# Finer FFN splitting for the second-to-last sequence, with low parts shared between Pool and Vector, tail reordering, and PE warm-up matmuls

A Trainium2 kernel in raw Bass, reviewed for correctness before it was run.

## The reference

~~~python
import numpy as np
import jax
import jax.numpy as jnp
def _softmax(x, axis=-1):
    return jax.nn.softmax(x, axis=axis)
def _gelu(x):
    return jax.nn.gelu(x, approximate=True)
def _silu(x):
    return jax.nn.silu(x)
def _sigmoid(x):
    return jax.nn.sigmoid(x)
def _layernorm(x, axis=-1, eps=1e-05):
    m = jnp.mean(x, axis=axis, keepdims=True)
    v = jnp.var(x, axis=axis, keepdims=True)
    return (x - m) / jnp.sqrt(v + eps)
def _scatter_add(tgt, idx, src, axis=0):
    return tgt.at[idx].add(src)
def _segment_sum(src, seg, n):
    return jax.ops.segment_sum(src, seg, n)
kernel_name = 'mk_audio_tower_d1_tok_audfeat1024_r4_1b0c00'
def setup_inputs(seed: int=0):
    np.random.seed(seed)
    _w = jnp.asarray
    def _rec_inputs():
        import jax
        import jax.numpy as jnp
        _rk = jax.random.key(seed)
        x = -0.000124254 + 0.999853 * jax.random.normal(jax.random.fold_in(_rk, 1), (16, 375, 256), jnp.float32)
        return x
    x = _rec_inputs()
    def _L0_tok_setup():
        import jax, jax.numpy as jnp
        import numpy as np
        CONTEXT = (-3, 0, 3)
        SUBSAMPLING = 1
        FEAT_DIM = 256
        OUT_DIM = 256
        key = jax.random.key(seed)
        k1, k2, k3 = jax.random.split(key, 3)
        mb, t = (32, 250)
        x = jax.random.normal(k1, (mb, t, FEAT_DIM), dtype=jnp.float32)
        in_dim = FEAT_DIM * len(CONTEXT)
        scale = 1.0 / np.sqrt(in_dim)
        W = jax.random.uniform(k2, (OUT_DIM, in_dim), dtype=jnp.float32, minval=-scale, maxval=scale)
        b = jax.random.uniform(k3, (OUT_DIM,), dtype=jnp.float32, minval=-scale, maxval=scale)
        return {'input': x, 'W': W, 'b': b}
    _L0_tok_all = _L0_tok_setup()
    _L0_tok_in = {k: v for k, v in _L0_tok_all.items() if k in ('W', 'b')}
    del _L0_tok_all
    def _L0_attn_setup():
        import jax, jax.numpy as jnp
        import numpy as np
        DIM = 256
        HID = 384
        K = 4
        N, T = (4, 1024)
        def _mk_forget_base(h, a=0.001, b=0.1, lo=-4.323, hi=-9.0):
            x = np.log(np.expm1(np.linspace(a, b, h, dtype=np.float64)))
            x = (x - x.min()) / (x.max() - x.min())
            x = x * abs(hi - lo) + hi
            return jnp.asarray(x, dtype=jnp.float32)
        key = jax.random.key(seed)
        ks = jax.random.split(key, 6)
        x = jax.random.normal(ks[0], (N, T, DIM), jnp.float32)
        Wi = jax.random.normal(ks[1], (2 * HID, DIM), jnp.float32) * DIM ** (-0.5)
        conv_w = jax.random.normal(ks[2], (HID, 1, K), jnp.float32) * K ** (-0.5)
        conv_b = jax.random.normal(ks[3], (HID,), jnp.float32) * 0.01
        Wg = jax.random.normal(ks[4], (2 * HID, HID), jnp.float32) * HID ** (-0.5)
        bg = jnp.zeros((2 * HID,), jnp.float32)
        forget_base = _mk_forget_base(HID)
        Wo = jax.random.normal(ks[5], (DIM, HID), jnp.float32) * HID ** (-0.5)
        return {'x': x, 'Wi': Wi, 'conv_w': conv_w, 'conv_b': conv_b, 'Wg': Wg, 'bg': bg, 'forget_base': forget_base, 'Wo': Wo}
    _L0_attn_all = _L0_attn_setup()
    _L0_attn_in = {k: v for k, v in _L0_attn_all.items() if k in ('Wi', 'conv_w', 'conv_b', 'Wg', 'bg', 'forget_base', 'Wo')}
    del _L0_attn_all
    def _L0_ffn_setup():
        import jax, jax.numpy as jnp
        import numpy as np
        def _binarize(w):
            alpha = jax.lax.stop_gradient(jnp.mean(jnp.abs(w), axis=1, keepdims=True))
            bw = alpha * jnp.sign(w)
            return w + jax.lax.stop_gradient(bw - w)
        key = jax.random.key(seed)
        k1, k2, k3, k4, k5 = jax.random.split(key, 5)
        D, H = (256, 1024)
        x = jax.random.normal(k1, (64, 196, D), dtype=jnp.float32)
        w1 = jax.random.normal(k2, (H, D), dtype=jnp.float32) * 0.02
        b1 = jax.random.normal(k3, (H,), dtype=jnp.float32) * 0.02
        w2 = jax.random.normal(k4, (D, H), dtype=jnp.float32) * 0.02
        b2 = jax.random.normal(k5, (D,), dtype=jnp.float32) * 0.02
        return {'x': x, 'w1': w1, 'b1': b1, 'w2': w2, 'b2': b2}
    _L0_ffn_all = _L0_ffn_setup()
    _L0_ffn_in = {k: v for k, v in _L0_ffn_all.items() if k in ('w1', 'b1', 'w2', 'b2')}
    del _L0_ffn_all
    return {'x': x, 'L0_tok_W': _L0_tok_in['W'], 'L0_tok_b': _L0_tok_in['b'], 'L0_attn_Wi': _L0_attn_in['Wi'], 'L0_attn_conv_w': _L0_attn_in['conv_w'], 'L0_attn_conv_b': _L0_attn_in['conv_b'], 'L0_attn_Wg': _L0_attn_in['Wg'], 'L0_attn_bg': _L0_attn_in['bg'], 'L0_attn_forget_base': _L0_attn_in['forget_base'], 'L0_attn_Wo': _L0_attn_in['Wo'], 'L0_ffn_w1': _L0_ffn_in['w1'], 'L0_ffn_b1': _L0_ffn_in['b1'], 'L0_ffn_w2': _L0_ffn_in['w2'], 'L0_ffn_b2': _L0_ffn_in['b2']}
def reference(x, L0_tok_W, L0_tok_b, L0_attn_Wi, L0_attn_conv_w, L0_attn_conv_b, L0_attn_Wg, L0_attn_bg, L0_attn_forget_base, L0_attn_Wo, L0_ffn_w1, L0_ffn_b1, L0_ffn_w2, L0_ffn_b2):
    import jax
    import jax.numpy as jnp
    def _L0_tok_ref(input, W, b):
        import jax, jax.numpy as jnp
        import numpy as np
        CONTEXT = (-3, 0, 3)
        SUBSAMPLING = 1
        FEAT_DIM = 256
        OUT_DIM = 256
        mb, t, d = input.shape
        offsets = [c - CONTEXT[0] for c in CONTEXT]
        width = CONTEXT[-1] - CONTEXT[0]
        t_out = (t - width - 1) // SUBSAMPLING + 1
        x = jnp.concatenate([input[:, o:o + (t_out - 1) * SUBSAMPLING + 1:SUBSAMPLING, :] for o in offsets], axis=-1)
        return jnp.einsum('btd,od->bto', x, W) + b
    def _L0_attn_ref(x, Wi, conv_w, conv_b, Wg, bg, forget_base, Wo):
        import jax, jax.numpy as jnp
        import numpy as np
        DIM = 256
        HID = 384
        K = 4
        N, T = (4, 1024)
        def _mk_forget_base(h, a=0.001, b=0.1, lo=-4.323, hi=-9.0):
            x = np.log(np.expm1(np.linspace(a, b, h, dtype=np.float64)))
            x = (x - x.min()) / (x.max() - x.min())
            x = x * abs(hi - lo) + hi
            return jnp.asarray(x, dtype=jnp.float32)
        gi = jnp.einsum('ntc,hc->nth', x, Wi)
        gate, u = jnp.split(gi, 2, axis=-1)
        u = jax.lax.conv_general_dilated(u.transpose(0, 2, 1), conv_w, window_strides=(1,), padding=[(K - 1, 0)], dimension_numbers=('NCH', 'OIH', 'NCH'), feature_group_count=HID) + conv_b[None, :, None]
        u = u.transpose(0, 2, 1)
        fg = jnp.einsum('nth,gh->ntg', u, Wg) + bg
        forget, inp = jnp.split(fg, 2, axis=-1)
        alpha = jnp.exp(-8.0 * jax.nn.softplus(forget_base) * jax.nn.sigmoid(forget))
        beta = jnp.sqrt(1.0 - alpha ** 2 + 1e-06)
        xt = beta * jax.nn.sigmoid(inp) * u
        def step(h, ax):
            a, xx = ax
            h = a * h + xx
            return (h, h)
        _, h = jax.lax.scan(step, jnp.zeros((x.shape[0], HID), x.dtype), (alpha.transpose(1, 0, 2), xt.transpose(1, 0, 2)))
        h = h.transpose(1, 0, 2)
        return jnp.einsum('nth,ch->ntc', jax.nn.gelu(gate, approximate=False) * h, Wo)
    def _L0_ffn_ref(x, w1, b1, w2, b2):
        import jax, jax.numpy as jnp
        import numpy as np
        def _binarize(w):
            alpha = jax.lax.stop_gradient(jnp.mean(jnp.abs(w), axis=1, keepdims=True))
            bw = alpha * jnp.sign(w)
            return w + jax.lax.stop_gradient(bw - w)
        bw1 = _binarize(w1)
        h = jnp.einsum('bsd,hd->bsh', x, bw1) + b1
        h = jax.nn.gelu(h, approximate=False)
        bw2 = _binarize(w2)
        out = jnp.einsum('bsh,dh->bsd', h, bw2) + b2
        return out
    h = _L0_tok_ref(x, L0_tok_W, L0_tok_b)
    h = h + _L0_attn_ref(_layernorm(h, axis=-1), L0_attn_Wi, L0_attn_conv_w, L0_attn_conv_b, L0_attn_Wg, L0_attn_bg, L0_attn_forget_base, L0_attn_Wo)
    h = h + _L0_ffn_ref(_layernorm(h, axis=-1), L0_ffn_w1, L0_ffn_b1, L0_ffn_w2, L0_ffn_b2)
    return h
_drawn_inputs = setup_inputs
def setup_inputs(seed=0):
    import zlib
    import numpy as np
    out = dict(_drawn_inputs(seed))
    spreads = {'L0_attn_bg': (0.0, 0.348)}
    factors = {'L0_ffn_b1': 7.313}
    for name, (base, spread) in spreads.items():
        noise = np.random.default_rng([zlib.crc32(name.encode()), seed]).standard_normal(out[name].shape)
        drawn = base * np.exp(spread * noise) if base else spread * noise
        out[name] = jnp.asarray(drawn.astype(out[name].dtype))
    for name, factor in factors.items():
        out[name] = (out[name] * factor).astype(out[name].dtype)
    return out
~~~

## The kernel before

This version passed the check below.

Parts that the change does not touch are left out, as marked.

~~~python
from contextlib import ExitStack
import concourse.bass as bass
from concourse import mybir
ALU = mybir.AluOpType
ACT = mybir.ActivationFunctionType
F32 = mybir.dt.float32
F32R = mybir.dt.float32r
P = 128
NSEQ = 16
T_IN = 375
DIM = 256
SHIFTS = (0, 3, 6)
T = T_IN - SHIFTS[-1]
TP = T + 1
TT = 123
NT = T // TT
KX = DIM // P
HID = 384
KH = HID // P
FF = 1024
KF = FF // P
PART = ((0, 6), (6, 8))
LAST_PART = ((0, 2), (2, 4), (4, 6), (6, 8))
TAPS = 4
NJ = len(SHIFTS) * KX
LN_EPS = 1e-5
BETA_EPS = 1e-6
GATE_C = -8.0
S_CONVW, S_CONVB, S_BG, S_BASE, S_B1 = 0, 12, 15, 21, 24
S_COLS = 32
SP_STEPS = 20
BANK_FG = (7, 0, 1, 5, 6, 4)
BANK_FG_FIRST = (5, 6, 7, 0, 1, 4)
BANK_T2 = (2, 3)
BANK_TOK = (7, 0, 1)
BANK_E = (5, 6, 4, 2, 3, 1, 5, 6)
BANK_T1 = (7, 0)
BANK_T1_FIRST = (5, 6)
BANK_T1_SECOND = (2, 3)
BANK_ALPHA = (2, 3)
BANK_E_NEXT_LAST = (7, 0, 1, 2, 3, 5, 6, 4)
BANK_ATT_LAST = (7, 0, 1)
BANK_T2_LAST = (7, 0)
BANK_E_LAST = (6, 4, 1, 2, 3, 5, 6, 4)
BANK_FFN_LAST = {-2: (2, 3, 5), -1: (7, 0, 1)}
BANK_U = (7, 0, 1)
BANK_GATE = (2, 3, 4)
GATE_ORDER = (2, 0, 1)
BANK_ATT = (5, 6, 4)
BANK_FFN = 2
def need(eng, sem, value):
    if isinstance(value, int) and value <= 0:
        return
    eng.wait_ge(sem, value)
def parts(n):
    return LAST_PART if at(n, NSEQ - 1) else PART
def fg_banks(n):
    return BANK_FG_FIRST if at(n, 0) or at(n, 1) else BANK_FG
def e_banks(n):
    return BANK_E_NEXT_LAST if at(n, NSEQ - 2) else BANK_E_LAST if at(n, NSEQ - 1) else BANK_E
def at(i, k):
    return isinstance(i, int) and i == k
def tower(nc, xT, wtokT, wiT, wgT, woT, w1T, w2T, params, rows, out):
    with ExitStack() as ctx:
        def sb(name, shape, dt=F32):
            return ctx.enter_context(nc.sbuf_tensor(name, shape, dt))
        def sem(name):
            return ctx.enter_context(nc.semaphore(name))
        ps = ctx.enter_context(nc.psum_tensor("ps", [P, 8, 512], F32))
# ... lines 70 to 83 left out
        ident = sb("ident", [P, P])
        ones = sb("ones", [P, P])
        mhalf = sb("mhalf", [P, NT])
        ln_bias = sb("ln_bias", [P, 1])
# ... lines 88 to 92 left out
        ffn_s = sb("ffn_s", [P, NT, DIM])
        xn1, xn2 = sb("xn1", [P, NT, DIM]), sb("xn2", [P, NT, DIM])
        stats = [sb(f"stats{j}", [P, NT, 6]) for j in (0, 1)]
        moment = [sb(f"moment{j}", [P, NT, 5]) for j in (0, 1)]
# ... lines 97 to 111 left out
        stage_c = g[:, :, :].rearrange("p a b -> p (a b)")[:, 0:KH * 2 * HID]
        g_h, g_l = sb("g_h", [P, KF, T], F32R), sb("g_l", [P, KF, T], F32R)
        in_x = [sem("in_x0"), sem("in_x1")]
        in_tok = [sem("in_tok0"), sem("in_tok1")]
        in_wi, in_wg, in_wo = sem("in_wi"), sem("in_wg"), sem("in_wo")
        in_w1, in_w2, in_par, in_row = sem("in_w1"), sem("in_w2"), sem("in_par"), sem("in_row")
        out_stored = [sem("out_stored0"), sem("out_stored1")]
        consts_ready, ident_zero, ident_ready, pads_ready = (
            sem("consts_ready"), sem("ident_zero"), sem("ident_ready"), sem("pads_ready"))
        w_hi, w_lo, wg_lo = sem("w_hi"), sem("w_lo"), sem("wg_lo")
        sp_step, sp_exp = sem("sp_step"), sem("sp_exp")
        sign_part, signs_ready, w2_step = sem("sign_part"), sem("signs_ready"), sem("w2_step")
        g_hi_last = sem("g_hi_last")
        folded = sem("folded")
        abs_ready, alpha_sum, alpha_ready = sem("abs_ready"), sem("alpha_sum"), sem("alpha_ready")
        x_hi, x_split = sem("x_hi"), sem("x_split")
        tok_done, h_ready = sem("tok_done"), sem("h_ready")
        bn_ready = [sem("bn_ready1"), sem("bn_ready2")]
        sums_ready, terms_ready = [sem("sums1"), sem("sums2")], [sem("terms1"), sem("terms2")]
        veps_ready, rstd_ready = [sem("veps1"), sem("veps2")], [sem("rstd1"), sem("rstd2")]
        xn1_ready, t1_done, xa_hi, xa_lo = sem("xn1_ready"), sem("t1_done"), sem("xa_hi"), sem("xa_lo")
        gi_done = sem("gi_done")
        tap0_ready, taps, u_hi, u_lo = sem("tap0_ready"), sem("taps"), sem("u_hi"), sem("u_lo")
        gate_ready = sem("gate_ready")
        fg_done, tanh_ready = sem("fg_done"), sem("tanh_ready")
# ... lines 137 to 140 left out
        att_done, h2_ready = sem("att_done"), sem("h2_ready")
        xn2_ready, t2_done, xb_hi, xb_lo = sem("xn2_ready"), sem("t2_done"), sem("xb_hi"), sem("xb_lo")
        ff1_done, g_ready, g_hi, g_lo = sem("ff1_done"), sem("g_ready"), sem("g_hi"), sem("g_lo")
        ffn_done, ffn_scaled, outb_ready, out_ready = (
            sem("ffn_done"), sem("ffn_scaled"), sem("outb_ready"), sem("out_ready"))
        def raw(a):
            return a.bitcast(F32)
        def steps(eng, body):
            for i in (0, 1):
# ... lines 150 to 199 left out
        def _(pool):
            pool.memset(ident[:, :], 0.0).then_inc(ident_zero, 1)
            pool.memset(ones[:, :], 1.0).then_inc(consts_ready, 1)
            pool.memset(mhalf[:, :], -0.5).then_inc(consts_ready, 1)
            pool.memset(ln_bias[:, :], 0.25 * (1.0 + BETA_EPS)).then_inc(consts_ready, 1)
            for padded in (xa_h, xa_l, xb_h, xb_l):
                pool.memset(raw(padded[:, :, T:TP]), 0.0).then_inc(pads_ready, 1)
            pool.wait_ge(ident_zero, 1)
            pool.affine_select(out=ident[:, :], in_=ident[:, :], compare_op=ALU.not_equal, fill=1.0, base=0,
                               pattern=[[-1, P]], channel_multiplier=1).then_inc(ident_ready, 1)
            pool.wait_ge(consts_ready, 3)
            def split_x(n, p):
                pool.wait_ge(x_hi, n + 1)
                hi, lo = (x1_h, x1_l) if at(n, 1) else (x_h[:, :, :], x_l[:, :, :])
                pool.tensor_tensor(lo, x_raw[:, p], raw(hi), ALU.subtract).then_inc(x_split, 1)
            def rsqrt(n, which):
                pool.wait_ge(veps_ready[which], n + 1)
# ... lines 217 to 230 left out
            def w2_signs():
                flat_sign = w2_sign[:, :, :].rearrange("p a b -> p (a b)")
                positive = g_h[:, :, :].rearrange("p a b -> p (a b)")[:, 0:KF * DIM]
                pool.wait_ge(in_w2, 16)
                pool.tensor_scalar(flat_sign, stage_b[:, :], 0.0, None, ALU.is_lt).then_inc(w2_step, 1)
                pool.tensor_scalar(positive, stage_b[:, :], 0.0, None, ALU.is_gt).then_inc(w2_step, 1)
                pool.wait_ge(w2_step, 2)
                pool.tensor_tensor(flat_sign, raw(positive), raw(flat_sign), ALU.subtract).then_inc(w2_step, 1)
                pool.wait_ge(w2_step, 3)
                pool.tensor_tensor(stage_b[:, :], stage_b[:, :], raw(flat_sign), ALU.mult).then_inc(w2_step, 1)
                pool.wait_ge(w2_step, 4)
            def fold_w2():
                half = KF * DIM // 2
                for k in range(3):
                    pool.tensor_tensor(stage_b[:, 0:half], stage_b[:, 0:half], stage_b[:, half:2 * half],
                                       ALU.add).then_inc(folded, 1)
                    pool.wait_ge(folded, k + 1)
                    half //= 2
            def fold_w1():
                pool.wait_ge(abs_ready, 1)
                pool.tensor_tensor(stage_a[:, 0:FF], stage_a[:, 0:FF], stage_a[:, FF:2 * FF],
                                   ALU.add).then_inc(folded, 1)
            def body(i, p):
                if at(i, 1):
                    residual(0, 0)
                if exists(i + 1) and not at(i, 0):
                    rsqrt(i + 1, 0)
                if exists(i + 2):
                    split_x(i + 2, p)
                if not at(i, 0):
                    residual(i, p)
                if exists(i - 1):
                    finish(i - 1, 1 - p)
            def finish(n, p):
                pool.wait_ge(outb_ready, n + 1)
                pool.wait_ge(ffn_scaled, n + 1)
                pool.tensor_tensor(outb[0:TT, p], outb[0:TT, p], ffn_s[0:TT], ALU.add).then_inc(out_ready, 1)
            def wg_low(k):
                pool.wait_ge(w_hi, 4)
                pool.tensor_tensor(wg_l[:, k], stage_c[:, k * 2 * HID:(k + 1) * 2 * HID], raw(wg_h[:, k]),
                                   ALU.subtract).then_inc(wg_lo, 1)
            split_x(0, 0)
            split_x(1, 1)
# ... lines 274 to 278 left out
            for padded in (u_h, u_l):
                pool.memset(raw(padded[:, :, T:TP]), 0.0).then_inc(pads_ready, 1)
            rsqrt(1, 0)
            w2_signs()
# ... lines 283 to 287 left out
        def _(act):
# ... lines 289 to 310 left out
            hi_part(wg_h[:, :, :].rearrange("p a b -> p (a b)"), stage_c[:, :], in_wg)
            def xa_parts(n, banks):
                for c in range(KX):
                    act.wait_ge(t1_done, 2 * n + c + 1)
                    if c == 0:
                        need(act, gi_done, 6 * n)
                    act.activation(xa_h[:, c, 0:T], ps[:, banks[c], 0:T], ACT.Copy).then_inc(xa_hi, 1)
            def last_tap(n, chunks=range(KH)):
                for c in chunks:
# ... lines 320 to 326 left out
            def gate_gelu(n, p, chunks=GATE_ORDER):
                act.wait_ge(gi_done, 6 * n + 2 * KH)
                need(act, y_ready, n - 1)
                for c in chunks:
                    act.activation(gate[:, p, c], ps[:, BANK_GATE[c], 0:T], ACT.Gelu).then_inc(gate_ready, 1)
            def u_parts(n, chunks=range(KH)):
                need(act, fg_done, 6 * n)
                for c in chunks:
                    act.wait_ge(taps, 9 * n + 3 * (c + 1) if at(n, 0) or at(n, 1) else 9 * n + 6 + c + 1)
                    act.activation(u_h[:, c, 0:T], uc[:, c], ACT.Copy).then_inc(u_hi, 1)
            def gates_tanh(n, ms=range(2 * KH)):
                for m in ms:
# ... lines 339 to 344 left out
                    act.activation(dst, ps[:, fg_banks(n)[m], 0:T], ACT.Tanh, scale=0.5,
                                   bias=half_bg[:, m:m + 1]).then_inc(tanh_ready, 1)
            def xb_parts(n, banks=BANK_T2):
                for c in range(KX):
                    act.wait_ge(t2_done, 2 * n + c + 1)
                    if c == 0:
                        need(act, ff1_done, 8 * n)
                    act.activation(xb_h[:, c, 0:T], ps[:, banks[c], 0:T], ACT.Copy).then_inc(xb_hi, 1)
            def decays(n):
                act.preload_act_table_set("natural_log_exp_and_others")
# ... lines 355 to 362 left out
                if at(n, NSEQ - 1):
                    xb_parts(n - 1)
                else:
                    act.wait_ge(decay_ready, 3 * n + 3)
                    need(act, xt_ready, n)
                    act.activation(beta[:, :, :], decay[:, :, :], ACT.Square).then_inc(sq_ready, 1)
                if at(n, 0):
                    u_parts(1, range(2, 3))
                act.wait_ge(sq_ready, n + 1)
                act.activation(beta[:, :, :], beta[:, :, :], ACT.Ln, scale=-0.25,
                               bias=ln_bias[:, 0:1]).then_inc(ln_ready, 1)
                act.wait_ge(ln_ready, n + 1)
                act.activation(beta[:, :, :], beta[:, :, :], ACT.Exp, scale=0.5).then_inc(beta_ready, 1)
            def ffn_gelu(n, half, chunks=None):
                for c in chunks or range(*parts(n)[half]):
                    act.wait_ge(ff1_done, 8 * n + c + 1)
                    if c == parts(n)[half][0]:
                        need(act, g_lo, 2 * n if at(n, NSEQ - 1) else 2 * n - 1 + half)
                    act.activation(g[:, c], ps[:, e_banks(n)[c], 0:T], ACT.Gelu, scale=alpha1[:, c:c + 1],
                                   bias=par[:, S_B1 + c:S_B1 + c + 1]).then_inc(g_ready, 1)
            def ffn_hi(n, half):
                a, b = parts(n)[half]
                act.wait_ge(g_ready, 8 * n + b)
                need(act, ffn_done, n)
                act.activation(g_h[:, a:b], g[:, a:b],
                               ACT.Copy).then_inc(g_hi, 1)
            def y_part_chunk(n, c):
                act.wait_ge(y_ready, n + 1 + c)
                if c == 0:
                    act.wait_ge(att_done, 3 * n)
                act.activation(y_h[:, c], state[:, c], ACT.Copy).then_inc(y_hi, 1)
            def y_part(n):
                act.wait_ge(y_ready, n + 1)
                need(act, att_done, 3 * n)
                act.activation(y_h[:, :, :], state[:, :, :], ACT.Copy).then_inc(y_hi, 1)
            act.wait_ge(in_par, 16)
# ... lines 399 to 407 left out
                gates_tanh(0, range(KH, 2 * KH))
                act.wait_ge(sp_step, SP_STEPS)
                decays(0)
                gate_gelu(1, 1)
                y_part(0)
                x_part(2, 0)
            def last(i, p):
                n = NSEQ - 1
                gates_tanh(n, range(KH))
                decays(n)
                act.preload_act_table_set("gelu_and_others")
                gates_tanh(n, range(KH, 2 * KH))
                ffn_gelu(n - 1, 0, range(0, 3))
                y_part_chunk(n, 0)
                ffn_gelu(n - 1, 0, range(3, 4))
                y_part_chunk(n, 1)
                ffn_gelu(n - 1, 0, range(4, 6))
                y_part_chunk(n, 2)
                ffn_hi(n - 1, 0)
                ffn_gelu(n - 1, 1)
                ffn_hi(n - 1, 1)
            def body(i, p):
                if at(i, 0):
                    return first(i, p)
                if at(i, NSEQ - 1):
                    return last(i, p)
                gates_tanh(i)
                if at(i, 1):
                    decays(i)
                    xb_parts(i - 1)
                    act.wait_ge(w_lo, 4)
                    act.wait_ge(alpha_ready, 1)
                else:
                    xb_parts(i - 1)
                    decays(i)
                ffn_gelu(i - 1, 0, range(0, 3))
                xa_parts(i + 1, BANK_T1)
                ffn_gelu(i - 1, 0, range(3, 6))
                ffn_gelu(i - 1, 1)
                y_part(i)
                ffn_hi(i - 1, 0)
                gate_gelu(i + 1, 1 - p, GATE_ORDER[:1])
                last_tap(i + 1)
                gate_gelu(i + 1, 1 - p, GATE_ORDER[1:])
                ffn_hi(i - 1, 1)
                if exists(i + 2):
                    x_part(i + 2, p)
# ... lines 455 to 463 left out
        def _(dve):
# ... lines 465 to 496 left out
            def lo_part(k, dst, src, hi):
                dve.wait_ge(w_hi, k)
                dve.tensor_tensor(dst, src, raw(hi), ALU.subtract).then_inc(w_lo, 1)
            def flat(a):
                return a[:, :, :].rearrange("p a b -> p (a b)")
# ... lines 502 to 504 left out
            def w1_signs():
# ... lines 506 to 508 left out
                dve.scalar_tensor_tensor(out=flat(w1_sign), in0=stage_a[:, :], scalar=0.0, in1=raw(flat(w1_sign)),
                                         op0=ALU.is_gt, op1=ALU.subtract).then_inc(signs_ready, 1)
            def add_tok(n, p):
                for t in range(NT):
# ... lines 513 to 519 left out
            def moments(n, which):
                st, mo = stats[which][0:TT], moment[which]
                dve.wait_ge(bn_ready[which], 3 * n + 3)
                dve.tensor_tensor(mo[0:TT, :, 0:2], st[:, :, 1:3], st[:, :, 4:6], ALU.add).then_inc(sums_ready[which], 1)
                dve.tensor_tensor(mo[0:TT, :, 2], st[:, :, 1], st[:, :, 4], ALU.subtract).then_inc(sums_ready[which], 1)
                dve.wait_ge(sums_ready[which], 2 * n + 2)
                dve.tensor_scalar(mo[0:TT, :, 3], mo[0:TT, :, 1], 1.0 / DIM, LN_EPS, ALU.mult,
# ... lines 527 to 534 left out
            def norm(n, p, which, xn, ready, transposed):
                dve.wait_ge(rstd_ready[which], n + 1)
                need(dve, transposed, 2 * n)
                for t in range(NT):
                    dve.tensor_scalar(xn[0:TT, t], h[0:TT, p, t], mean[which][0:TT, t:t + 1],
                                      rstd[which][0:TT, t:t + 1], ALU.subtract, ALU.mult).then_inc(ready, 1)
            def xa_low(n, banks):
                for c in range(KX):
                    dve.wait_ge(xa_hi, 2 * n + c + 1)
                    dve.tensor_tensor(xa_l[:, c, 0:T], ps[:, banks[c], 0:T], raw(xa_h[:, c, 0:T]),
                                      ALU.subtract).then_inc(xa_lo, 1)
            def conv(n, delays):
                for d in delays:
# ... lines 548 to 569 left out
            def u_low(n, chunks=range(KH)):
                for c in chunks:
                    dve.wait_ge(u_hi, 3 * n + c + 1)
                    dve.tensor_tensor(u_l[:, c, 0:T], uc[:, c], raw(u_h[:, c, 0:T]), ALU.subtract).then_inc(u_lo, 1)
            def input_term(n):
                dve.wait_ge(tanh_ready, 6 * n + 6)
                dve.scalar_tensor_tensor(out=state[:, :, :], in0=state[:, :, :], scalar=1.0, in1=uc[:, :, :],
                                         op0=ALU.add, op1=ALU.mult).then_inc(v_ready, 1)
            def xb_low(n, banks=BANK_T2):
                for c in range(KX):
                    dve.wait_ge(xb_hi, 2 * n + c + 1)
                    dve.tensor_tensor(xb_l[:, c, 0:T], ps[:, banks[c], 0:T], raw(xb_h[:, c, 0:T]),
                                      ALU.subtract).then_inc(xb_lo, 1)
            def scale_input(n, a=0, b=KH):
                if a == 0:
# ... lines 585 to 593 left out
                                           ALU.add).then_inc(scanned, 1)
            def gated(n, p):
                dve.wait_ge(scanned, 3 * n + 3)
                dve.wait_ge(gate_ready, 3 * n + 3)
                dve.tensor_tensor(state[:, :, :], state[:, :, :], gate[:, p], ALU.mult).then_inc(y_ready, 1)
            def y_low(n):
                dve.wait_ge(y_hi, n + 1)
                dve.tensor_tensor(y_l[:, :, :], state[:, :, :], raw(y_h[:, :, :]), ALU.subtract).then_inc(y_lo, 1)
            def ffn_low(n, half):
                a, b = parts(n)[half]
                if at(n, NSEQ - 1) and half in (1, 2):
                    dve.wait_ge(g_hi_last, half)
                else:
                    dve.wait_ge(g_hi, 2 * n + (2 if half == 3 else half + 1))
                dve.tensor_tensor(g_l[:, a:b], g[:, a:b], raw(g_h[:, a:b]), ALU.subtract).then_inc(g_lo, 1)
            def add_att(n, p):
                banks = BANK_ATT_LAST if at(n, NSEQ - 1) else BANK_ATT
                for t in range(NT):
                    dve.wait_ge(att_done, 3 * n + t + 1)
                    dve.tensor_tensor(h[0:TT, p, t], h[0:TT, p, t], ps[0:TT, banks[t], 0:DIM],
                                      ALU.add).then_inc(h2_ready, 1)
                for t in range(NT):
                    dve.wait_ge(h2_ready, 3 * n + t + 1)
                    dve.bn_stats(stats[1][0:TT, t], h[0:TT, p, t]).then_inc(bn_ready[1], 1)
                moments(n, 1)
            def scale_ffn(n):
                dve.wait_ge(ffn_done, n + 1)
                need(dve, out_ready, n)
                for t in range(NT):
                    ins = dve.tensor_tensor(ffn_s[0:TT, t], ffn_tile(n, t), alpha2[0:TT, :], ALU.mult)
# ... lines 624 to 651 left out
            def last(i, p):
# ... lines 653 to 676 left out
                def low_chunk(c):
                    dve.wait_ge(y_hi, n + 1 + c)
                    dve.tensor_tensor(y_l[:, c], state[:, c], raw(y_h[:, c]), ALU.subtract).then_inc(y_lo, 1)
                input_chunk(0)
                input_chunk(1)
                scale_chunk(0)
                scale_chunk(1)
                scan_chunk(0)
                input_chunk(2)
                gated_chunk(0)
                scan_chunk(1)
                scale_chunk(2)
                gated_chunk(1)
                scan_chunk(2)
                low_chunk(0)
                gated_chunk(2)
                low_chunk(1)
                low_chunk(2)
                ffn_low(n - 1, 0)
                add_att(n, p)
                ffn_low(n - 1, 1)
                norm(n, p, 1, xn2, xn2_ready, t2_done)
                scale_ffn(n - 1)
            def body(i, p):
                if at(i, 0):
                    return first(i, p)
                if at(i, NSEQ - 1):
                    return last(i, p)
                input_term(i)
                if at(i, 1):
                    add_att(0, 0)
                    norm(0, 0, 1, xn2, xn2_ready, t2_done)
                    dve.wait_ge(xn2_ready, NT)
                    add_tok(2, 0)
                    xb_low(0)
                else:
                    xb_low(i - 1)
                    add_tok(i + 1, 1 - p)
# ... lines 715 to 722 left out
                y_low(i)
                ffn_low(i - 1, 0)
                conv(i + 1, (1,))
                ffn_low(i - 1, 1)
                conv(i + 1, (2, 3))
                u_low(i + 1)
                add_att(i, p)
                norm(i, p, 1, xn2, xn2_ready, t2_done)
                scale_ffn(i - 1)
            steps(dve, body)
            n = NSEQ - 1
            p = n % 2
            xb_low(n, BANK_T2_LAST)
            for part in range(len(parts(n))):
                if part in (1, 2):
                    a, b = parts(n)[part]
                    dve.wait_ge(g_ready, 8 * n + b)
                    dve.wait_ge(ffn_done, n)
                    dve.tensor_copy(g_h[:, a:b], g[:, a:b]).then_inc(g_hi_last, 1)
                ffn_low(n, part)
            dve.wait_ge(outb_ready, n + 1)
            dve.wait_ge(out_ready, n)
            for t in range(NT):
                dve.wait_ge(ffn_done, n + 1 + t)
                dve.tensor_tensor(ffn_s[0:TT, t], ffn_tile(n, t), alpha2[0:TT, :],
                                  ALU.mult).then_inc(ffn_scaled, 1)
                dve.wait_ge(ffn_scaled, n + 1 + t)
                dve.tensor_tensor(outb[0:TT, p, t], outb[0:TT, p, t], ffn_s[0:TT, t], ALU.add).then_inc(out_ready, 1)
        @block.tensor
        def _(pe):
            def split_product(acc, pairs, first=True, last=True):
                for k, (a, b) in enumerate(pairs):
                    ins = pe.matmul(acc, a, b, start=(first and k == 0), stop=(last and k == len(pairs) - 1))
                return ins
            def A_first():
                def add(t, j, which):
                    f0 = t * TT + SHIFTS[j // KX]
                    xh, xl = (x[:, j % KX, f0:f0 + TT] for x in (x_h, x_l))
                    pairs = [(xh, tok_wh[:, j]), (xh, tok_wl[:, j]), (xl, tok_wh[:, j])]
                    return split_product(ps[0:TT, BANK_TOK[t], 0:DIM], [pairs[w] for w in which],
                                         j == 0 and 0 in which, j == NJ - 1 and 2 in which)
                pe.wait_ge(x_hi, 1)
                pe.wait_ge(w_hi, 1)
                for t in range(NT):
                    for j in range(NJ // 2):
                        add(t, j, (0,))
                pe.wait_ge(w_lo, 1)
# ... lines 770 to 781 left out
            def A(n):
                if at(n, 0):
                    return A_first()
                pe.wait_ge(x_split, n + 1)
                xs = (x1_h, x1_l) if at(n, 1) else (x_h, x_l)
                for t in range(NT):
                    if at(n, 1):
# ... lines 789 to 797 left out
                    ins.then_inc(tok_done, 1)
            def transposes(n, xn, ready, banks, done):
                for t in range(NT):
                    pe.wait_ge(ready, 3 * n + t + 1)
# ... lines 802 to 806 left out
            def B(n, prev):
                for m in range(2 * KH):
# ... lines 809 to 813 left out
                    if at(n, 1) and m in (0, 1, 2, 5):
                        pe.wait_ge(tanh_ready, 6 if m == 5 else m + 3)
                    bank = BANK_U[m] if m < KH else BANK_GATE[m - KH]
                    f0 = HID + m * P if m < KH else (m - KH) * P
# ... lines 818 to 828 left out
            def C_forget(n):
                if at(n, 0) or at(n, 1):
                    for k in range(KH):
                        pe.wait_ge(u_lo, 3 * n + k + 1)
                        for m in range(KH):
                            if k == KH - 1:
                                gate_part(n, m, k).then_inc(fg_done, 1)
                            else:
                                gate_part(n, m, k)
                    return
                for m in range(KH):
                    for k in range(KH):
# ... lines 841 to 844 left out
            def C_input(n, ms=range(KH, 2 * KH)):
                for m in ms:
                    if at(n, 0) or at(n, 1):
                        if m == 2 * KH - 1:
                            pe.wait_ge(gate_ready, 3 * n + 1)
                    else:
                        pe.wait_ge(h2_ready, 3 * (n - 1) + (m - KH) + 1)
                    for k in range(KH):
                        ins = gate_part(n, m, k)
                    ins.then_inc(fg_done, 1)
            def D(n, prev):
                banks = BANK_ATT_LAST if at(n, NSEQ - 1) else BANK_ATT
                for t in range(NT):
                    if at(n, 0):
                        pe.wait_ge(tanh_ready, 6 + (1, 2, 6)[t])
                    elif at(n, NSEQ - 1):
                        pe.wait_ge(g_ready, 8 * prev + t + 1)
                    elif t < 2:
                        pe.wait_ge(g_ready, 8 * prev + 7 + t)
                    else:
                        pe.wait_ge(gate_ready, 3 * (n + 1) + 1)
                    for k in range(KH):
                        if t == 0 and (k == 0 or at(n, NSEQ - 1)):
                            pe.wait_ge(y_lo, n + 1 + k)
                        yh, yl = (y[:, k, t * TT:(t + 1) * TT] for y in (y_h, y_l))
                        ins = split_product(ps[0:TT, banks[t], 0:DIM],
                                            [(yh, wo_h[:, k]), (yh, wo_l[:, k]), (yl, wo_h[:, k])],
                                            k == 0, k == KH - 1)
                    ins.then_inc(att_done, 1)
            def E(n, half):
                for c in range(*parts(n)[half]):
                    if at(n, NSEQ - 2):
                        held = {0: 1, 1: 2, 2: 3, 5: 4, 6: 5, 7: 6}
                        if c in held:
                            pe.wait_ge(tanh_ready, 6 * (n + 1) + held[c])
                    elif c < 3 and exists(n + 1):
                        pe.wait_ge(tanh_ready, 6 * (n + 1) + 4 + c)
                    if at(n, NSEQ - 1) and c == 3:
# ... lines 883 to 887 left out
                    for k in range(KX):
                        if c == 0:
                            pe.wait_ge(xb_lo, 2 * n + k + 1)
                        w = w1_sign[:, k, c * P:(c + 1) * P]
                        ins = split_product(ps[:, e_banks(n)[c], 0:TP], [(w, xb_h[:, k]), (w, xb_l[:, k])],
                                            k == 0, k == KX - 1)
                    ins.then_inc(ff1_done, 1)
            def ffn_pairs(t, a, b):
                return [(gp[:, c, t * TT:(t + 1) * TT], w2_sign[:, c]) for c in range(a, b) for gp in (g_h, g_l)]
            def F(n):
                if exists(n + 2):
                    pe.wait_ge(gate_ready, 3 * (n + 2) + 3)
                for k, (a, b) in enumerate(parts(n)):
                    pe.wait_ge(g_lo, 2 * n + k + 1)
                    for t in (0, 2):
                        split_product(ffn_tile(n, t), ffn_pairs(t, a, b), a == 0, b == KF)
                split_product(ffn_tile(n, 1), ffn_pairs(1, 0, KF)).then_inc(ffn_done, 1)
            def F_last(n):
                for k, (a, b) in enumerate(parts(n)):
                    pe.wait_ge(g_lo, 2 * n + k + 1)
                    for t in range(NT):
                        if k == 0 and t == 2:
                            pe.wait_ge(g_ready, 8 * n + (6 if at(n, NSEQ - 2) else 3))
                        ins = split_product(ffn_tile(n, t), ffn_pairs(t, a, b), a == 0, b == KF)
                        if b == KF and (t == NT - 1 or at(n, NSEQ - 1)):
                            ins.then_inc(ffn_done, 1)
            A(0)
            A(1)
            pe.wait_ge(ident_ready, 1)
            transposes(0, xn1, xn1_ready, BANK_T1_FIRST, t1_done)
            pe.wait_ge(w_lo, 3)
            pe.wait_ge(pads_ready, 4)
            B(0, -1)
            pe.wait_ge(wg_lo, KH)
            pe.wait_ge(pads_ready, 6)
            def body(i, p):
                if at(i, 0):
                    C_forget(0)
                    pe.wait_ge(gate_ready, 3)
                    transposes(1, xn1, xn1_ready, BANK_T1_SECOND, t1_done)
                    C_input(0)
                    B(1, -1)
                    return
                if at(i, NSEQ - 1):
                    C_forget(i)
                    C_input(i, [KH])
                    pe.wait_ge(ffn_scaled, i - 1)
                    transposes(i - 1, xn2, xn2_ready, BANK_T2, t2_done)
                    C_input(i, [KH + 1, KH + 2])
                    E(i - 1, 0)
                    E(i - 1, 1)
                    D(i, i - 1)
                    F_last(i - 1)
                    return
                C_forget(i)
                C_input(i)
                if at(i, 1):
                    pe.wait_ge(consts_ready, 3)
                    pe.wait_ge(folded, 4)
                    pe.wait_ge(gate_ready, 6)
                    for c in range(KF):
                        ins = pe.matmul(ps[:, BANK_ALPHA[0], 2 * c:2 * c + 2], stage_a[:, c * P:(c + 1) * P],
                                        ones[:, 0:2], start=True, stop=True)
                    ins.then_inc(alpha_sum, 1)
                    pe.matmul(ps[:, BANK_ALPHA[1], 0:DIM], ones[:, :], stage_b[:, 0:DIM], start=True,
                              stop=True).then_inc(alpha_sum, 1)
                    pe.wait_ge(w_lo, 4)
                    D(0, -1)
                    A(2)
                    pe.wait_ge(alpha_ready, 2)
                    transposes(0, xn2, xn2_ready, BANK_T2, t2_done)
                else:
                    pe.wait_ge(ffn_scaled, i - 1)
                    transposes(i - 1, xn2, xn2_ready, BANK_T2, t2_done)
                    A(i + 1)
                E(i - 1, 0)
                transposes(i + 1, xn1, xn1_ready, BANK_T1, t1_done)
                E(i - 1, 1)
                B(i + 1, i - 1)
                D(i, i - 1)
                F(i - 1)
            steps(pe, body)
            n = NSEQ - 1
            transposes(n, xn2, xn2_ready, BANK_T2_LAST, t2_done)
            for part in range(len(parts(n))):
                E(n, part)
            F_last(n)
def chunked(a, k):
    import numpy as np
    return np.ascontiguousarray(a.reshape(k, P, a.shape[1]).transpose(1, 0, 2).reshape(P, k * a.shape[1]))
def kernel(x, L0_tok_W, L0_tok_b, L0_attn_Wi, L0_attn_conv_w, L0_attn_conv_b, L0_attn_Wg, L0_attn_bg,
           L0_attn_forget_base, L0_attn_Wo, L0_ffn_w1, L0_ffn_b1, L0_ffn_w2, L0_ffn_b2):
    import numpy as np
    import concourse.bacc as bacc
    from concourse.bass_utils import run_bass_kernel_spmd
    def cols(v):
        return np.asarray(v).reshape(-1, P).T
    conv_w = np.asarray(L0_attn_conv_w).reshape(KH, P, TAPS).transpose(1, 0, 2).reshape(P, KH * TAPS)
    arrays = {
# ... lines 987 to 998 left out
    args = [nc.dram_tensor(name, a.shape, F32, kind="ExternalInput").ap() for name, a in arrays.items()]
    out = nc.dram_tensor("out", (NSEQ, T, DIM), F32, kind="ExternalOutput").ap()
    tower(nc, *args, out.rearrange("s (t p) d -> s p t d", p=TT))
    r = run_bass_kernel_spmd(nc, [arrays], core_ids=[0])
    return r.results[0]["out"]
~~~

## The change

The change shortens the tail of the 16-sequence pipeline. Sequence 14's FFN is cut into four two-chunk parts instead of a six and a two, with the low halves of the first two parts computed on Pool and of the last two on Vector, so that the second FFN matmul can start earlier. The final attention chunks are interleaved with those GELUs, the last transposes move ahead of the last FFN part, and the scaling of sequence 14's FFN output moves off the critical path. Dummy matmuls on a constant tile keep the TensorE clock up at the start and before the last attention projection.

~~~diff
--- before.py
+++ after.py
@@ -27,8 +27,9 @@
 BETA_EPS = 1e-6
 GATE_C = -8.0
 S_CONVW, S_CONVB, S_BG, S_BASE, S_B1 = 0, 12, 15, 21, 24
 S_COLS = 32
+WARM_UP, KEEP_WARM = 11, 12
 SP_STEPS = 20
 BANK_FG = (7, 0, 1, 5, 6, 4)
 BANK_FG_FIRST = (5, 6, 7, 0, 1, 4)
 BANK_T2 = (2, 3)
@@ -52,9 +53,9 @@
     if isinstance(value, int) and value <= 0:
         return
     eng.wait_ge(sem, value)
 def parts(n):
-    return LAST_PART if at(n, NSEQ - 1) else PART
+    return LAST_PART if at(n, NSEQ - 2) or at(n, NSEQ - 1) else PART
 def fg_banks(n):
     return BANK_FG_FIRST if at(n, 0) or at(n, 1) else BANK_FG
 def e_banks(n):
     return BANK_E_NEXT_LAST if at(n, NSEQ - 2) else BANK_E_LAST if at(n, NSEQ - 1) else BANK_E
@@ -120,8 +121,9 @@
             sem("consts_ready"), sem("ident_zero"), sem("ident_ready"), sem("pads_ready"))
         w_hi, w_lo, wg_lo = sem("w_hi"), sem("w_lo"), sem("wg_lo")
         sp_step, sp_exp = sem("sp_step"), sem("sp_exp")
         sign_part, signs_ready, w2_step = sem("sign_part"), sem("signs_ready"), sem("w2_step")
+        g_lo_pool = sem("g_lo_pool")
         g_hi_last = sem("g_hi_last")
         folded = sem("folded")
         abs_ready, alpha_sum, alpha_ready = sem("abs_ready"), sem("alpha_sum"), sem("alpha_ready")
         x_hi, x_split = sem("x_hi"), sem("x_split")
@@ -249,11 +251,19 @@
             def fold_w1():
                 pool.wait_ge(abs_ready, 1)
                 pool.tensor_tensor(stage_a[:, 0:FF], stage_a[:, 0:FF], stage_a[:, FF:2 * FF],
                                    ALU.add).then_inc(folded, 1)
+            def ffn_low_pool(part):
+                n = NSEQ - 2
+                a, b = parts(n)[part]
+                pool.wait_ge(g_hi, 2 * n + part + 1)
+                pool.tensor_tensor(g_l[:, a:b], g[:, a:b], raw(g_h[:, a:b]), ALU.subtract).then_inc(g_lo_pool, 1)
             def body(i, p):
                 if at(i, 1):
                     residual(0, 0)
+                if at(i, NSEQ - 1):
+                    ffn_low_pool(0)
+                    ffn_low_pool(1)
                 if exists(i + 1) and not at(i, 0):
                     rsqrt(i + 1, 0)
                 if exists(i + 2):
                     split_x(i + 2, p)
@@ -376,9 +386,11 @@
             def ffn_gelu(n, half, chunks=None):
                 for c in chunks or range(*parts(n)[half]):
                     act.wait_ge(ff1_done, 8 * n + c + 1)
                     if c == parts(n)[half][0]:
-                        need(act, g_lo, 2 * n if at(n, NSEQ - 1) else 2 * n - 1 + half)
+                        need(act, g_lo, 2 * n if len(parts(n)) > 2 else 2 * n - 1 + half)
+                        if at(n, NSEQ - 1):
+                            act.wait_ge(g_lo_pool, 2)
                     act.activation(g[:, c], ps[:, e_banks(n)[c], 0:T], ACT.Gelu, scale=alpha1[:, c:c + 1],
                                    bias=par[:, S_B1 + c:S_B1 + c + 1]).then_inc(g_ready, 1)
             def ffn_hi(n, half):
                 a, b = parts(n)[half]
@@ -416,17 +428,19 @@
                 gates_tanh(n, range(KH))
                 decays(n)
                 act.preload_act_table_set("gelu_and_others")
                 gates_tanh(n, range(KH, 2 * KH))
-                ffn_gelu(n - 1, 0, range(0, 3))
+                ffn_gelu(n - 1, 0)
+                ffn_hi(n - 1, 0)
+                ffn_gelu(n - 1, 1, [2])
                 y_part_chunk(n, 0)
-                ffn_gelu(n - 1, 0, range(3, 4))
+                ffn_gelu(n - 1, 1, [3])
                 y_part_chunk(n, 1)
-                ffn_gelu(n - 1, 0, range(4, 6))
+                ffn_hi(n - 1, 1)
                 y_part_chunk(n, 2)
-                ffn_hi(n - 1, 0)
-                ffn_gelu(n - 1, 1)
-                ffn_hi(n - 1, 1)
+                for part in (2, 3):
+                    ffn_gelu(n - 1, part)
+                    ffn_hi(n - 1, part)
             def body(i, p):
                 if at(i, 0):
                     return first(i, p)
                 if at(i, NSEQ - 1):
@@ -602,10 +616,12 @@
             def ffn_low(n, half):
                 a, b = parts(n)[half]
                 if at(n, NSEQ - 1) and half in (1, 2):
                     dve.wait_ge(g_hi_last, half)
+                elif at(n, NSEQ - 1):
+                    dve.wait_ge(g_hi, 2 * (n + 1) + (1 if half == 0 else 2))
                 else:
-                    dve.wait_ge(g_hi, 2 * n + (2 if half == 3 else half + 1))
+                    dve.wait_ge(g_hi, 2 * n + half + 1)
                 dve.tensor_tensor(g_l[:, a:b], g[:, a:b], raw(g_h[:, a:b]), ALU.subtract).then_inc(g_lo, 1)
             def add_att(n, p):
                 banks = BANK_ATT_LAST if at(n, NSEQ - 1) else BANK_ATT
                 for t in range(NT):
@@ -691,13 +707,12 @@
                 low_chunk(0)
                 gated_chunk(2)
                 low_chunk(1)
                 low_chunk(2)
-                ffn_low(n - 1, 0)
+                ffn_low(n - 1, 2)
                 add_att(n, p)
-                ffn_low(n - 1, 1)
+                ffn_low(n - 1, 3)
                 norm(n, p, 1, xn2, xn2_ready, t2_done)
-                scale_ffn(n - 1)
             def body(i, p):
                 if at(i, 0):
                     return first(i, p)
                 if at(i, NSEQ - 1):
@@ -732,8 +747,9 @@
             steps(dve, body)
             n = NSEQ - 1
             p = n % 2
             xb_low(n, BANK_T2_LAST)
+            scale_ffn(n - 1)
             for part in range(len(parts(n))):
                 if part in (1, 2):
                     a, b = parts(n)[part]
                     dve.wait_ge(g_ready, 8 * n + b)
@@ -753,8 +769,11 @@
             def split_product(acc, pairs, first=True, last=True):
                 for k, (a, b) in enumerate(pairs):
                     ins = pe.matmul(acc, a, b, start=(first and k == 0), stop=(last and k == len(pairs) - 1))
                 return ins
+            def busy(bank, n):
+                for _ in range(n):
+                    pe.matmul(ps[:, bank, 0:P], ones[:, :], ones[:, :], start=True, stop=True)
             def A_first():
                 def add(t, j, which):
                     f0 = t * TT + SHIFTS[j // KX]
                     xh, xl = (x[:, j % KX, f0:f0 + TT] for x in (x_h, x_l))
@@ -858,8 +877,10 @@
                     if at(n, 0):
                         pe.wait_ge(tanh_ready, 6 + (1, 2, 6)[t])
                     elif at(n, NSEQ - 1):
                         pe.wait_ge(g_ready, 8 * prev + t + 1)
+                        if t == 0:
+                            busy(banks[0], KEEP_WARM)
                     elif t < 2:
                         pe.wait_ge(g_ready, 8 * prev + 7 + t)
                     else:
                         pe.wait_ge(gate_ready, 3 * (n + 1) + 1)
@@ -901,17 +922,25 @@
                     pe.wait_ge(g_lo, 2 * n + k + 1)
                     for t in (0, 2):
                         split_product(ffn_tile(n, t), ffn_pairs(t, a, b), a == 0, b == KF)
                 split_product(ffn_tile(n, 1), ffn_pairs(1, 0, KF)).then_inc(ffn_done, 1)
-            def F_last(n):
-                for k, (a, b) in enumerate(parts(n)):
-                    pe.wait_ge(g_lo, 2 * n + k + 1)
+            def F_last(n, ks):
+                for k in ks:
+                    a, b = parts(n)[k]
+                    if at(n, NSEQ - 1):
+                        pe.wait_ge(g_lo, 2 * n + k + 1)
+                    elif k < 2:
+                        pe.wait_ge(g_lo_pool, k + 1)
+                    else:
+                        pe.wait_ge(g_lo, 2 * n + k - 1)
                     for t in range(NT):
                         if k == 0 and t == 2:
                             pe.wait_ge(g_ready, 8 * n + (6 if at(n, NSEQ - 2) else 3))
                         ins = split_product(ffn_tile(n, t), ffn_pairs(t, a, b), a == 0, b == KF)
                         if b == KF and (t == NT - 1 or at(n, NSEQ - 1)):
                             ins.then_inc(ffn_done, 1)
+            pe.wait_ge(consts_ready, 1)
+            busy(BANK_FFN, WARM_UP)
             A(0)
             A(1)
             pe.wait_ge(ident_ready, 1)
             transposes(0, xn1, xn1_ready, BANK_T1_FIRST, t1_done)
@@ -933,12 +962,14 @@
                     C_input(i, [KH])
                     pe.wait_ge(ffn_scaled, i - 1)
                     transposes(i - 1, xn2, xn2_ready, BANK_T2, t2_done)
                     C_input(i, [KH + 1, KH + 2])
-                    E(i - 1, 0)
-                    E(i - 1, 1)
+                    for part in range(len(parts(i - 1))):
+                        E(i - 1, part)
                     D(i, i - 1)
-                    F_last(i - 1)
+                    F_last(i - 1, range(0, 3))
+                    transposes(i, xn2, xn2_ready, BANK_T2_LAST, t2_done)
+                    F_last(i - 1, range(3, 4))
                     return
                 C_forget(i)
                 C_input(i)
                 if at(i, 1):
@@ -967,12 +998,11 @@
                 D(i, i - 1)
                 F(i - 1)
             steps(pe, body)
             n = NSEQ - 1
-            transposes(n, xn2, xn2_ready, BANK_T2_LAST, t2_done)
             for part in range(len(parts(n))):
                 E(n, part)
-            F_last(n)
+            F_last(n, range(0, 4))
 def chunked(a, k):
     import numpy as np
     return np.ascontiguousarray(a.reshape(k, P, a.shape[1]).transpose(1, 0, 2).reshape(P, k * a.shape[1]))
 def kernel(x, L0_tok_W, L0_tok_b, L0_attn_Wi, L0_attn_conv_w, L0_attn_conv_b, L0_attn_Wg, L0_attn_bg,
~~~

## The check

The check is the build for the chip, then a run in the instruction-level simulator with its race detector on. The run must end, and the outputs must be finite and agree with the reference within bounds. The ways it can end:

A. it passes
B. a data race: two accesses to the same memory (SBUF, PSUM or DRAM) that nothing orders, a PSUM bank conflict among them
C. a semaphore race: a wait that different increments can meet, or an increment or clear that is not ordered with a wait and can change what the wait sees
D. deadlock or hang: instructions wait on each other for ever, whether the build finds the cycle, the simulator stops, or the run times out
E. NaN or inf turns up in an output or on the way
F. wrong values: finite, but they differ from the reference by more than the check allows
G. a read of memory that was never written or still holds another tile's data, or an access out of bounds
H. the build refuses the kernel: no space, an operand or instruction that the hardware rules do not allow, or a check of the builder such as low-precision accumulation
I. the chip stops the program with an error

## The review, before the run

**Counts.**
- `g_hi`: sequences 0..13 give 28, sequence 14 now gives 29..32, and sequence 15 gives 33 and 34. `ffn_low_pool` waits for 29 and 30, and `ffn_low(14, 2)` and `ffn_low(14, 3)` for 31 and 32. `ffn_low(15, ·)` waits for `2 * (n + 1) + 1` = 33 and then 34. These match.
- `g_lo`: 28 after sequence 13, 29 and 30 from Vector for sequence 14, and 31..34 for sequence 15. `F_last(14)` waits for 29 and 30 at k = 2 and 3, and `F_last(15)` for 31..34. Parts 0 and 1 of sequence 14 use `g_lo_pool` 1 and 2.
- `ffn_done`: 14 from `F`, 15 after `F_last(14, range(3, 4))`, then 18. No wait changes meaning.

**SBUF reuse.**
- `g`: GELU of sequence 15 waits for `g_lo` 30 and `g_lo_pool` 2, so both sets of readers are finished.
- `g_h` and `g_l`: `ffn_hi(14, ·)` waits for `ffn_done` 14. Pool follows it through `g_hi`, so the reads of `F(13)` are over. Sequence 15 is held by `ffn_done` 15.
- `ffn_s`: `scale_ffn(14)` waits for `out_ready` 14. The final writes wait for 15.

**Progress.** PE's early `transposes(15)` needs `norm(15)`, which needs `add_att(15)` and `ffn_low(14, 3)`. Those need only D(15) and ACT work on E(14), both issued earlier. `scale_ffn(14)` follows `xb_low(15)`; PE issues `F_last(14, 3)` before E(15). Pool's two subtractions do not depend on its later `residual(15)`. No cycle was found.

**Dummy matmuls.** `ones` is guarded by `consts_ready` 1, the first Pool increment in order. Bank 2 is idle at the start. Bank 7 is filled only after `g_ready` 113, when GELU chunk 0 has read it, and D restarts it with `start=True`. Plain fp32 matmuls on `ones` already existed.

**PSUM banks of `F_last(14)`: the place that deserves the least trust.** `BANK_FFN_LAST[-2]` is (2, 3, 5), one bank per output tile. `BANK_E_NEXT_LAST` is (7, 0, 1, 2, 3, 5, 6, 4), so these banks hold E(14) chunks 3, 4 and 5 until ACT's GELU reads them. `ffn_tile` is not shown, but the guard `8 * n + 6` at t = 2 fits bank 5 and chunk 5.

Before the change, part 0 was chunks 0..5, so the k = 0 wait on `g_lo` covered all three reads. ACT also ran GELU 4 and 5 before `y_part_chunk(n, 2)`, so D's `y_lo` wait covered them too.

Now k = 0 waits only for `g_lo_pool` 1, which implies chunks 0 and 1. The remaining cover per tile is:
- t = 0, bank 2, chunk 3: D waits for `y_lo` 18, hence `y_hi` 18, hence `y_part_chunk(15, 2)`. ACT issues that after `ffn_hi(14, 1)`, which waited for `g_ready` 116. Safe.
- t = 1, bank 3, chunk 4: GELU 4 runs in `for part in (2, 3)`, after `y_part_chunk(15, 2)`. PE has seen `g_ready` 115 at most, from D at t = 2, and needs 117. No wait supplies it.
- t = 2, bank 5, chunk 5: the explicit `g_ready` 118 wait. Safe, but it comes after the t = 1 matmuls are issued.

So PE's first `start` write into bank 3 and ACT's `activation(g[:, 4], ps[:, 3, 0:T], ACT.Gelu, ...)` have no semaphore path between them. On the likely schedule GELU 4 finishes during D's matmuls, so values would stay right, but a detector that follows semaphore order should report it. The Trainium skill's PSUM page says the chip does not arbitrate a TensorE write against an engine read in the same bank and quadrant.

**Other checks.** E(15) banks 6, 4 and 1 are free through `xb_lo`, which follows all of sequence 14's GELUs and `add_att(15)`. Transposes into banks 7 and 0 follow `add_att(15)`. Shapes, dtypes and numerics match the earlier Vector form of the same subtraction.

Chances: A 0.20, B 0.70, C 0.02, D 0.03, E 0.01, F 0.02, G 0.01, H 0.01, I 0.00.

Forecast: B.

## The result

The version failed with a data race.

~~~text
PsumBankConflict: PSUM bank conflict (core 0): PE WRITE(ps) and the earlier Activation READ(ps) both use PSUM bank 3, partitions 0-31, and nothing orders them: the earlier instruction is Activation instruction #587 and engine PE is only synchronized with Activation instructions through #586. Two engines may not access one 2048-byte PSUM bank within the same 32-partition quadrant at the same time, reads included and whether or not their bytes overlap (here partitions 0-127 on Activation and 0-122 on PE): the bank is one single-ported RAM per partition and the hardware does not arbitrate. On trn2 the NEFF runs to completion and NRT reports TRAINIUM_NC_ERROR_TYPE_PSUM_COLLISION (NRT_EXEC_COMPLETED_WITH_ERR, code 1004), a colliding read can return corrupted data and a colliding Activation or DVE write is mostly dropped; measured for every pairing of a PE write, an Activation read or write and a DVE read or write in one block, clean across quadrants and across banks. Order the two with a semaphore wait, or put them on different banks. (neuron-cc's scheduler fences such pairs, in a pass concourse does not run; Tile serializes the accesses to each PSUM bank.)
Prior Instruction I-923 : ACT Activation wait:S[g_lo]>=28 out=[dt.float32@g_set+1476:[[2952, 128], [1, 369]]] in=[dt.float32@ps_set+1536:[[4096, 128], [1, 369]], dt.float32@par_set+28:[[32, 128], [1, 1]], dt.float32@alpha1_set+4:[[8, 128], [1, 1]], 0] func=ActivationFunctionType.Gelu  update:S[g_ready]++1
Current Instruction I-3668 :  PE Matmult out=[dt.float32@ps_set+1536:[[4096, 123], [1, 256]]] in=[dt.float32r@w2_sign_set:[[2048, 128], [1, 256]], dt.float32r@g_h_set+123:[[2952, 128], [1, 123]]] start_tensor_calc=True stop_tensor_calc=False tile_size=(128, 128) tile_position=(0, 0) 
~~~

## The repair

A later version passed the same check. Against the failing version:

~~~diff
--- before.py
+++ after.py
@@ -927,20 +927,20 @@
                 for k in ks:
                     a, b = parts(n)[k]
                     if at(n, NSEQ - 1):
                         pe.wait_ge(g_lo, 2 * n + k + 1)
                     elif k < 2:
                         pe.wait_ge(g_lo_pool, k + 1)
                     else:
                         pe.wait_ge(g_lo, 2 * n + k - 1)
                     for t in range(NT):
-                        if k == 0 and t == 2:
-                            pe.wait_ge(g_ready, 8 * n + (6 if at(n, NSEQ - 2) else 3))
+                        if k == 0 and (at(n, NSEQ - 2) or t == 2):
+                            pe.wait_ge(g_ready, 8 * n + (4 + t if at(n, NSEQ - 2) else 3))
                         ins = split_product(ffn_tile(n, t), ffn_pairs(t, a, b), a == 0, b == KF)
                         if b == KF and (t == NT - 1 or at(n, NSEQ - 1)):
                             ins.then_inc(ffn_done, 1)
             pe.wait_ge(consts_ready, 1)
             busy(BANK_FFN, WARM_UP)
             A(0)
             A(1)
             pe.wait_ge(ident_ready, 1)
             transposes(0, xn1, xn1_ready, BANK_T1_FIRST, t1_done)
~~~

## Why

**The two instructions.** The tool names an ACT Gelu that reads `ps_set+1536` and a PE matmul that writes `ps_set+1536`. A bank holds 512 fp32 columns, so offset 1536 is bank 3.

The Gelu writes `g_set+1476`, and 1476 = 4 · 369, which is chunk 4. Its bias column `par_set+28` is `S_B1 + 4`, which agrees. Its wait `S[g_lo]>=28` is `need(act, g_lo, 2 * n if len(parts(n)) > 2 ...)` with n = 14, issued because chunk 4 opens part 2. `BANK_E_NEXT_LAST` puts chunk 4 in bank 3.

The matmul reads `g_h_set+123`, so t = 1 and chunk 0. With `start_tensor_calc=True` it is the first matmul of `F_last(14, ...)` for k = 0, t = 1. `BANK_FFN_LAST[-2]` puts that tile in bank 3 as well.

**What ordered them before.** Part 0 used to be chunks 0 to 5, and two chains covered the read.
- `F_last` at k = 0 waited for `g_lo` 29, which came from `ffn_low(14, 0)`, which waited for `g_hi` 29, which came from `ffn_hi(14, 0)` after `g_ready` 8 · 14 + 6 = 118.
- ACT ran `ffn_gelu(n - 1, 0, range(4, 6))` before `y_part_chunk(n, 2)`, so the `y_lo` 18 wait in D covered chunks 4 and 5 too.

**What the change removed.** With `LAST_PART`, part 0 is chunks 0 and 1, and `pe.wait_ge(g_lo_pool, k + 1)` at k = 0 implies only `g_ready` 114. ACT now runs chunk 4 in `for part in (2, 3)`, after `y_part_chunk(n, 2)`. So `y_lo` 18 reaches only as far as that copy, which in ACT's program is the activation just before the chunk 4 Gelu. This fits "only synchronized with Activation instructions through #586" with the Gelu as #587.

The remaining guard, `if k == 0 and t == 2`, waits for 118. It stands after the t = 1 matmuls in PE order, so it cannot protect them.

**The repair.** The condition becomes `if k == 0 and (at(n, NSEQ - 2) or t == 2)` and the value becomes `4 + t` for sequence 14.
- t = 1 waits for 117. In the code printed, `g_ready` is incremented by ACT's `ffn_gelu` alone, for sequence 14 in chunk order, so 117 means that the chunk 4 Gelu has completed its read of bank 3. This is the wait that removes the reported conflict.
- t = 0 waits for 116. The `y_lo` chain already gave this, since `ffn_hi(14, 1)` waits for `g_ready` 116 before `y_part_chunk(n, 2)`. It states the cover explicitly.
- t = 2 still waits for 118, and sequence 15 still waits for 123 at t = 2 only.

The repair cures the fault: it adds the missing completion order, and the repaired version passed the same check. It adds no cycle: the repaired run ended, and E(14), which those Gelus wait for, stands before D(15) and `F_last(14)` in PE's program.

**Not settled.** A repair with the t = 1 wait alone is not run. No run shows how close in time the two accesses come, or whether the failing version's values would have been right.

## On a chip

It could do harm: the Trainium skill's PSUM page says that a TensorE write meeting a ScalarE read in one bank and quadrant raises `PSUM_COLLISION` and that the reader mostly gets wrong data. A Gelu later than the `start` write would also read overwritten sums, by the code. Whether the accesses meet depends on timing that nothing shown measures; PE has D's matmuls and tile 0 to issue first, so some runs might be clean.

## The review in hindsight

The forecast was right in the letter, bank, chunk, tile and engines. The deciding step was to line up `BANK_FFN_LAST[-2]` against `BANK_E_NEXT_LAST` and then ask, for each output tile, which wait implies that the Gelu of chunk 3, 4 or 5 has finished. It also saw that two earlier covers, the six-chunk part 0 and the Gelu order before `y_part_chunk(n, 2)`, had both gone.

One small flaw: "PE has seen `g_ready` 115 at most, from D at t = 2" counts only direct waits. Through the `y_lo` chain that the review used one line earlier for t = 0, PE is ordered after 116. The conclusion stands, since 117 is needed. The remark that chunk 4 likely finishes during D's matmuls rests on no measurement.

## What to carry to other kernels

When a block of work is cut into smaller parts, a wait on "part 0 done" covers fewer producers than before. List every bank or buffer that the old wait protected, including those that have nothing to do with the data it names, and find the new wait for each.

Moving an instruction later in one engine's program can also break an order that another engine had only through an unrelated semaphore. Where a loop writes one bank per trip, check the guard for each trip, because a wait in a later trip protects nothing issued earlier.
